# A change to a kernel

A Trainium2 kernel in Tile. Each change is traced through the code before it is run; then its result is given, and at the end why.

## The inputs

From the reference program:

~~~python
kernel_name = 'mk_adj_resnorm_d2_adj_512_8be6e3'
def setup_inputs(seed: int = 0):
    np.random.seed(seed)
    _w = jnp.asarray
    def _rec_inputs():
        import jax
        import jax.numpy as jnp
        _gk = jax.random.key(seed)
        x = -0.001547 + 1.001 * jax.random.normal(jax.random.fold_in(_gk, 1), (128, 128, 512), jnp.float32)
        _w = (1.0 + jnp.arange(128, dtype=jnp.float32)) ** -0.5
        _w = _w / _w.mean()
        _pij = jnp.clip(0.125 * _w[:, None] * _w[None, :], 0.0, 1.0)
        _a = jax.random.uniform(jax.random.fold_in(_gk, 2), (128, 128)) < _pij
        _a = jnp.logical_or(_a, jnp.swapaxes(_a, -1, -2))
        _a = jnp.logical_or(_a, jnp.eye(128, dtype=bool))
        _af = _a.astype(jnp.float32)
        _af = _af * jax.random.uniform(jax.random.fold_in(_gk, 3), (128, 128), jnp.float32, 0.05, 0.237401)
        adj = _af
        return x, adj
    x, adj = _rec_inputs()
    def _L0_gnn_setup():
        import jax, jax.numpy as jnp
        import numpy as np
        key = jax.random.key(seed)
        k1, k2, k3, k4 = jax.random.split(key, 4)
        B, D, N = (4, 128, 512)
        scale = 1.0 / np.sqrt(2 * D)
        x = jax.random.normal(k1, (B, D, N), dtype=jnp.float32)
        W1 = jax.random.normal(k2, (D, D), dtype=jnp.float32) * scale
        W2 = jax.random.normal(k3, (D, D), dtype=jnp.float32) * scale
        b = jax.random.normal(k4, (D,), dtype=jnp.float32) * scale
        return {'x': x, 'W1': W1, 'W2': W2, 'b': b}
    _L0_gnn_all = _L0_gnn_setup()
    _L0_gnn_in = {k: v for k, v in _L0_gnn_all.items() if k in ('b', )}
    del _L0_gnn_all
    def _L1_gnn_setup():
        import jax, jax.numpy as jnp
        import numpy as np
        B, N, D, H = (16, 1025, 512, 8)
        LN_EPS = 1e-05
        def _make_mask(key, n):
            n_proto = n - 1
            adj = jax.random.bernoulli(key, 0.03, (n_proto, n_proto)).astype(jnp.float32)
            adj = jnp.clip(adj + adj.T + jnp.eye(n_proto, dtype=jnp.float32), 0.0, 1.0)
            mask = jnp.zeros((n, n), dtype=jnp.float32)
            mask = mask.at[0, :].set(1.0).at[:, 0].set(1.0)
            mask = mask.at[1:, 1:].set(adj)
            return mask
        key = jax.random.key(seed)
        ks = jax.random.split(key, 7)
        s = 1.0 / np.sqrt(D)
        return {'x': jax.random.normal(ks[0], (B, N, D), dtype=jnp.float32), 'w_qkv': jax.random.uniform(ks[1], (D, 3 * D), dtype=jnp.float32, minval=-s, maxval=s), 'w_proj': jax.random.uniform(ks[2], (D, D), dtype=jnp.float32, minval=-s, maxval=s), 'b_proj': jnp.zeros((D,), dtype=jnp.float32), 'ln_gamma': jnp.ones((D,), dtype=jnp.float32), 'ln_beta': jnp.zeros((D,), dtype=jnp.float32), 'attn_mask': _make_mask(ks[3], N)}
    _L1_gnn_all = _L1_gnn_setup()
    _L1_gnn_in = {k: v for k, v in _L1_gnn_all.items() if k in ('w_qkv', 'w_proj', 'b_proj', 'ln_gamma', 'ln_beta', )}
    del _L1_gnn_all
    return {
        "x": x,
        "adj": adj,
        "L0_gnn_b": _L0_gnn_in["b"],
        "L1_gnn_w_qkv": _L1_gnn_in["w_qkv"],
        "L1_gnn_w_proj": _L1_gnn_in["w_proj"],
        "L1_gnn_b_proj": _L1_gnn_in["b_proj"],
        "L1_gnn_ln_gamma": _L1_gnn_in["ln_gamma"],
        "L1_gnn_ln_beta": _L1_gnn_in["ln_beta"],
    }
~~~

## The kernel

This version passes the check below.

~~~python
from contextlib import ExitStack
import concourse.bass as bass
import concourse.tile as tile
from concourse import mybir
from concourse.bass import ds, ts
from concourse.masks import make_identity
from concourse._compat import with_exitstack
F32 = mybir.dt.float32
AF = mybir.ActivationFunctionType
ALU = mybir.AluOpType
AX = mybir.AxisListType
@with_exitstack
def kernel_body(
    ctx: ExitStack,
    tc: tile.TileContext,
    x: bass.AP,
    adj: bass.AP,
    l0_b: bass.AP,
    w_qkv: bass.AP,
    w_proj: bass.AP,
    b_proj: bass.AP,
    ln_gamma: bass.AP,
    ln_beta: bass.AP,
    out: bass.AP,
):
    nc = tc.nc
    B, P, D = x.shape
    H = 8
    HD = D // H
    KC = D // P
    G = 4
    GT = G * P
    HT = GT // 2
    HE = D // 2
    NG = B // G
    NP = H // 2
    Q = 4
    QS = P // Q
    LA = 10
    EPS = 1e-5
    SCALE = HD ** -0.5
    const = ctx.enter_context(tc.tile_pool(name="const", bufs=1))
    sb = ctx.enter_context(tc.tile_pool(name="sb", bufs=1))
    small = ctx.enter_context(tc.tile_pool(name="small", bufs=4))
    dram = ctx.enter_context(tc.tile_pool(name="dram", bufs=3, space=bass.MemoryType.DRAM))
    psum = ctx.enter_context(tc.tile_pool(name="psum", bufs=1, space=bass.MemoryType.PSUM))
    pin = tc.keep_in_program_order
    def pe(*args, **kwargs):
        pin(nc.tensor.matmul(*args, **kwargs))
    def tt(eng, dst, a, b, op):
        pin(eng.tensor_tensor(dst, a, b, op))
    adj_sb = const.tile([P, P], F32, name="adj_sb")
    pin(nc.sync.dma_start(out=adj_sb, in_=adj))
    bias0 = const.tile([P, 1], F32, name="bias0")
    pin(nc.sync.dma_start(out=bias0, in_=l0_b.unsqueeze(1)))
    def broadcast(name, src):
        t = const.tile([P, D], F32, name=name)
        pin(nc.scalar.dma_start(out=t, in_=src.partition_broadcast(P)))
        return t
    be_bc = broadcast("be_bc", ln_beta)
    bp_bc = broadcast("bp_bc", b_proj)
    ga_bc = broadcast("ga_bc", ln_gamma)
    xs = {}
    FIRST = ("x", "x", "x", "x", "z", "z", "xr", "xr")
    def load(f):
        tag = FIRST[f] if f < len(FIRST) else "x"
        t = sb.tile([P, D], F32, tag=tag, name=f"x_{f}", bufs=4 if tag == "x" else 2)
        pin(nc.sync.dma_start(out=t, in_=x[f]))
        xs[f] = t
    def weight_load(w, src, col1, col2, cols, width):
        rows = src.rearrange("(d c p) e -> d p c e", d=2, p=P)
        for i, d, col in ((0, 0, col1), (3, 0, col2), (1, 1, col1), (2, 1, col2)):
            pin(
                nc.sync.dma_start(
                    out=w[:, i, :, ds(cols, width)], in_=rows[d, :, :, ds(col + cols, width)]
                )
            )
    def weight_sums(w, cols, width):
        t = w[:, :, :, ds(cols, width)]
        b11, b21, b22, b12 = (t[:, i] for i in range(4))
        tt(nc.gpsimd, t[:, 4], b12, b11, ALU.subtract)
        tt(nc.gpsimd, t[:, 6], b22, b12, ALU.subtract)
        tt(nc.gpsimd, t[:, 5], b22, t[:, 4], ALU.subtract)
        tt(nc.gpsimd, t[:, 3], b21, t[:, 5], ALU.subtract)
    WQK = [P, 7, 2, D]
    wqk = sb.tile(WQK, F32, tag="wqk", name="wqk")
    wv = const.tile([P, 7, 2, HE], F32, name="wv")
    wp = const.tile([P, 7, 2, HE], F32, name="wp")
    for f in range(4):
        load(f)
    weight_load(wqk, w_qkv, 0, D, 0, HE)
    load(4)
    weight_load(wqk, w_qkv, 0, D, HE, HE)
    for f in range(5, 8):
        load(f)
    ident = const.tile([P, P], F32, name="ident")
    make_identity(nc, ident)
    mhalf = const.tile([P, 1], F32, name="mhalf")
    pin(nc.gpsimd.memset(mhalf, -0.5))
    adjT = const.tile([P, P], F32, name="adjT")
    pt0 = psum.tile([P, P], F32, tag="po", name="pt0")
    pin(nc.tensor.transpose(pt0, adj_sb, ident))
    pin(nc.vector.tensor_copy(adjT, pt0))
    mask = const.tile([P, P], F32, name="mask")
    pin(nc.vector.tensor_scalar(mask, adj_sb, 0.0, -3.0e38, ALU.is_equal, ALU.mult))
    class Unit:
        def __init__(self, name, lefts, mm, out):
            self.name, self.lefts, self.mm, self.out = name, lefts, mm, out
            self.banks, self.snaps = {}, {}
        def product(self, i):
            bank, first = {1: (1, True), 6: (1, False), 7: (1, False), 2: (2, True),
                           5: (3, True), 3: (3, False), 4: (4, True)}[i]
            if first:
                self.banks[bank] = psum.tile(
                    [P, 2, HT], F32, tag=f"b{bank}", name=f"b{bank}_{self.name}"
                )
            self.mm(self.banks[bank], i - 1, self.lefts[i], first)
        def snap(self, k):
            t = sb.tile([P, 2, HT], F32, tag=f"u{k}", name=f"u{k}_{self.name}")
            pin(nc.scalar.copy(t, self.banks[1]))
            self.snaps[k] = t
        def result(self, half, col):
            bank, k = {(0, 0): (2, 1), (0, 1): (3, 2), (1, 0): (4, 3), (1, 1): (3, 3)}[half, col]
            pin(
                nc.vector.tensor_tensor(
                    self.out[half, col], self.banks[bank], self.snaps[k], ALU.add
                )
            )
    def left_sums(name, a11, a12, a21, a22):
        s = [
            sb.tile([P, 2, HT], F32, tag=f"{name[0]}s{k}", name=f"s{k}_{name}") for k in range(1, 5)
        ]
        return dict(zip((1, 2, 3, 4, 5, 6, 7), (a11, a12, s[3], a22, s[0], s[1], s[2]))), (
            (s[0], a21, a22, ALU.add),
            (s[1], s[0], a11, ALU.subtract),
            (s[2], a11, a21, ALU.subtract),
            (s[3], a12, s[1], ALU.subtract),
        )
    def run_sums(sums, eng=None):
        for dst, a, b, op in sums:
            tt(eng or nc.gpsimd, dst, a, b, op)
    def weight_stationary(w, cols):
        def mm(bank, i, left, first):
            for k in range(2):
                for c in range(2):
                    pe(
                        bank[:, k],
                        lhsT=w[:, i, c, ds(cols + k * P, P)],
                        rhs=left[:, c],
                        start=first and k == 0 and c == 0,
                        stop=True,
                        skip_group_check=True,
                    )
        return mm
    def tokens_stationary(w):
        def mm(bank, i, left, first):
            for k in range(2):
                for c in range(2):
                    pe(
                        bank[:, k],
                        lhsT=left[:, c, ts(k, P)],
                        rhs=w[:, i, c],
                        start=first and k == 0 and c == 0,
                        stop=True,
                        skip_group_check=True,
                    )
        return mm
    NC = 6
    stat_of = {}
    def bn(src, mv, k):
        st = small.tile([P, 6], F32, tag="st", name=f"st_{k}_{mv.name}")
        pin(nc.vector.bn_stats(st, src))
        pin(nc.vector.bn_aggr(mv[:, k], st))
    def finish_stats(mv, keys):
        n = len(keys)
        if n == 0:
            return
        sh = small.tile([P, NC], F32, tag="sh", name=f"sh_{mv.name}")
        pin(nc.vector.tensor_scalar(sh[:, :n], mv[:, :n, 0], -1.0, None, ALU.mult))
        rs = small.tile([P, NC], F32, tag="rs", name=f"rs_{mv.name}")
        pin(nc.gpsimd.tensor_scalar(rs[:, :n], mv[:, :n, 1], EPS, None, ALU.add))
        tt(nc.gpsimd, rs[:, :n], rs[:, :n], mhalf.to_broadcast([P, n]), ALU.pow)
        tt(nc.gpsimd, sh[:, :n], sh[:, :n], rs[:, :n], ALU.mult)
        for k, key in enumerate(keys):
            stat_of[key] = rs[:, k : k + 1], sh[:, k : k + 1]
    def normalize(dst, src, key):
        rs, sh = stat_of.pop(key)
        pin(nc.scalar.activation(dst, src, AF.Identity, bias=sh, scale=rs))
    pas, rr, x1s, xts, x1T, spill = {}, {}, {}, {}, {}, {}
    def l0_mm(f, tag="pa"):
        pas[f] = psum.tile([P, D], F32, tag=tag, name=f"pa_{f}")
        pe(pas[f], lhsT=adjT, rhs=xs[f], start=True, stop=True)
    def l0_max(f):
        amax = small.tile([P, 1], F32, tag="amax", name=f"amax_{f}")
        pin(nc.vector.tensor_reduce(amax, pas.pop(f), AX.X, ALU.max))
        rr[f] = small.tile([P, 1], F32, tag="r", name=f"r_{f}")
        pin(nc.vector.tensor_scalar(rr[f], amax, bias0, 0.0, ALU.add, ALU.max))
    def l0_add(f):
        pin(nc.scalar.activation(xs[f], xs[f], AF.Identity, bias=rr.pop(f)))
    def l0_norm(f):
        if f == 2 * G - 1:
            x1s[f] = sb.tile([P, KC, P], F32, tag="pT", name=f"x1_{f}").rearrange("p c b -> p (c b)")
        else:
            x1s[f] = sb.tile([P, D], F32, tag="x1", name=f"x1_{f}", bufs=2)
        normalize(x1s[f], xs.pop(f), ("y", f))
    def l0_transpose(f):
        g, j = divmod(f, G)
        if j == 0:
            xts[g] = sb.tile([P, Q, KC, G, QS], F32, tag="xt", name=f"xt_{g}")
        pin(
            nc.vector.transpose(
                xts[g][:, :, :, j].rearrange("p q c b -> p c q b"),
                x1s[f].rearrange("p (c q a) -> p c q a", c=KC, q=Q),
            )
        )
    def l0_transpose_pe(f):
        g, j = divmod(f, G)
        if j == 0:
            x1T[g] = sb.tile([P, KC, G, Q, QS], F32, tag="x1T", name=f"x1T_{g}", bufs=2)
        ps = psum.tile([P, KC, P], F32, tag=f"pss{j % 2}", name=f"pt_{f}")
        for c in range(KC):
            pin(nc.tensor.transpose(ps[:, c], x1s[f][:, ts(c, P)], ident))
        pin(nc.scalar.copy(x1T[g][:, :, j].rearrange("p c i b -> p c (i b)"), ps))
    def l0_move(g, part):
        if part == 0:
            x1T[g] = sb.tile([P, KC, G, Q, QS], F32, tag="x1T", name=f"x1T_{g}", bufs=2)
        for i in range(2 * part, 2 * part + 2):
            for q in range(Q):
                pin(
                    nc.sync.dma_start(
                        out=x1T[g][ds(q * QS, QS), :, :, i], in_=xts[g][ds(i * QS, QS), q]
                    )
                )
    def l0_spill(f):
        t = x1s.pop(f)
        tt(nc.gpsimd, t, t, be_bc, ALU.add)
        spill[f] = dram.tile([P, D], F32, tag="spill", name=f"spill_{f}", bufs=24)
        pin(nc.sync.dma_start(out=spill[f], in_=t))
    x_lefts, qk, vs = {}, {}, {}
    def x_sums(g):
        t = x1T.pop(g).rearrange("p c j i b -> p c (j i b)")
        blocks = [t[:, ds(2 * d, 2), ds(h * HT, HT)] for h in range(2) for d in range(2)]
        x_lefts[g], sums = left_sums(f"x_{g}", *blocks)
        return sums
    def qk_unit(g, q):
        for h in range(2):
            qk[g, q, h] = sb.tile([P, 2, 2, HT], F32, tag="qk", name=f"qk_{g}_{q}_{h}", bufs=6)
        out = {(h, c): qk[g, q, h][:, c] for h in range(2) for c in range(2)}
        return Unit(f"qk_{g}_{q}", x_lefts[g], weight_stationary(wqk, 2 * q * P), out)
    def v_unit(g):
        for h in range(2):
            vs[g, h] = sb.tile([P, 2, D], F32, tag="v", name=f"v_{g}_{h}", bufs=3)
        out = {(h, c): vs[g, h][:, :, ds(c * HE, HE)] for h in range(2) for c in range(2)}
        return Unit(f"v_{g}", x_lefts.pop(g), tokens_stationary(wv), out)
    pss, prob, psums, pT, pos, oT = {}, {}, {}, {}, {}, {}
    def place(b):
        g, j = divmod(b, G)
        return g, j // 2, j % 2
    def scores(b):
        g, h, jj = place(b)
        pss[b] = [
            psum.tile([P, NP, P], F32, tag=f"pss{par}", name=f"pss{par}_{b}") for par in range(2)
        ]
        for pr in range(NP):
            for par in range(2):
                t = qk[g, pr // 2, h][ds(par * HD, HD), :, pr % 2, ts(jj, P)]
                pe(pss[b][par][:, pr], lhsT=t[:, 0], rhs=t[:, 1], start=True, stop=True)
    def softmax_max(b):
        s = sb.tile([P, 2, NP, P], F32, tag="s", name=f"s_{b}")
        for par in range(2):
            pin(
                nc.vector.scalar_tensor_tensor(
                    s[:, par],
                    pss[b][par],
                    SCALE,
                    mask.unsqueeze(1).to_broadcast([P, NP, P]),
                    ALU.mult,
                    ALU.add,
                )
            )
        del pss[b]
        prob[b] = s.rearrange("p a h m -> p (a h) m")
        nmax = small.tile([P, H], F32, tag="nmax", name=f"nmax_{b}")
        pin(nc.vector.tensor_reduce(nmax, prob[b], AX.X, ALU.max, negate=True))
        return nmax
    def softmax_exp(b, nmax):
        psums[b] = small.tile([P, H], F32, tag="sums", name=f"sums_{b}")
        for i in range(H):
            pin(
                nc.scalar.activation(
                    prob[b][:, i],
                    prob[b][:, i],
                    AF.Exp,
                    bias=nmax[:, i : i + 1],
                    accum_out=psums[b][:, i : i + 1],
                )
            )
    def softmax_div(b):
        rec = small.tile([P, H], F32, tag="rec", name=f"rec_{b}")
        pin(nc.vector.reciprocal(rec, psums.pop(b)))
        p = prob[b]
        tt(nc.vector, p, p, rec.unsqueeze(2).to_broadcast([P, H, P]), ALU.mult)
    def prob_transpose(b):
        u = sb.tile([P, Q, H, QS], F32, tag="pu", name=f"pu_{b}")
        pin(
            nc.vector.transpose(
                u.rearrange("p q h b -> p h q b"),
                prob.pop(b).rearrange("p h (q a) -> p h q a", q=Q),
            )
        )
        return u
    def prob_move(b, u):
        hop = dram.tile([Q, QS, Q, H * QS], F32, tag="hop", name=f"hop_{b}")
        pin(
            nc.sync.dma_start(
                out=hop.rearrange("i a q f -> (i a) (q f)"), in_=u.rearrange("p q h b -> p (q h b)")
            )
        )
        pT[b] = sb.tile([P, Q, H, QS], F32, tag="pT", name=f"pT_{b}")
        for q in range(Q):
            pin(
                nc.sync.dma_start(
                    out=pT[b][ds(q * QS, QS)].rearrange("a i h b -> a i (h b)"),
                    in_=hop[:, :, q].rearrange("i a f -> a i f"),
                )
            )
    def attend(b):
        g, h, jj = place(b)
        v, t = vs[g, h], pT.pop(b)
        pos[b] = psum.tile([P, NP, P], F32, tag="po", name=f"po_{b}")
        for pr in range(NP):
            for par in range(2):
                pe(
                    pos[b][ds(par * HD, HD), pr],
                    lhsT=v[:, jj, ds((2 * pr + par) * HD, HD)],
                    rhs=t[:, :, par * NP + pr],
                    start=True,
                    stop=True,
                )
    def attend_copy(b):
        g, h, jj = place(b)
        if jj == 0:
            oT[g, h] = sb.tile([P, KC, HT], F32, tag="oT", name=f"oT_{g}_{h}", bufs=3)
        pin(nc.scalar.copy(oT[g, h][:, :, ts(jj, P)], pos.pop(b)))
    o_lefts, os_ = {}, {}
    def o_sums(g):
        blocks = [oT[g, h][:, ds(2 * d, 2)] for h in range(2) for d in range(2)]
        o_lefts[g], sums = left_sums(f"o_{g}", *blocks)
        run_sums(sums)
    def o_unit(g):
        for h in range(2):
            os_[g, h] = sb.tile([P, 2, D], F32, tag="o", name=f"o_{g}_{h}", bufs=3)
        out = {(h, c): os_[g, h][:, :, ds(c * HE, HE)] for h in range(2) for c in range(2)}
        return Unit(f"o_{g}", o_lefts.pop(g), tokens_stationary(wp), out)
    def last_load():
        w = sb.tile(WQK, F32, tag="wqk", name="wlast")[:, :2].rearrange("p a b e -> p (a b) e")
        pin(nc.sync.dma_start(out=w, in_=w_proj.rearrange("(c p) e -> p c e", p=P)))
        return w
    def last_project(b, w):
        g, h, jj = place(b)
        pp = psum.tile([P, D], F32, tag="pa", name=f"pp_{b}")
        for c in range(KC):
            pe(pp, lhsT=oT[g, h][:, c, ts(jj, P)], rhs=w[:, c], start=c == 0, stop=c == KC - 1)
        if jj == 0:
            t = sb.tile([P, 2, 2, HT], F32, tag="qk", name=f"o_{g}_{h}", bufs=6)
            os_[g, h] = t.rearrange("p a b e -> p a (b e)")
        return pp
    zs, xr = {}, {}
    def o_of(b):
        g, h, jj = place(b)
        return os_[g, h][:, jj]
    def tail_bias(b):
        if place(b)[0] < NG - 1:
            tt(nc.gpsimd, o_of(b), o_of(b), bp_bc, ALU.add)
    def tail_reload(b):
        tag, bufs = ("xr", 2) if b < B - 2 * G else ("x", 4)
        xr[b] = sb.tile([P, D], F32, tag=tag, name=f"xr_{b}", bufs=bufs)
        pin(nc.sync.dma_start(out=xr[b], in_=spill.pop(b)))
    def tail_inner(b):
        tag = "z" if b < B - 2 * G or b % 2 else "x1"
        zs[b] = sb.tile([P, D], F32, tag=tag, name=f"z_{b}", bufs=2)
        normalize(zs[b], o_of(b), ("o", b))
    def tail_residual(b, eng):
        tt(eng, zs[b], zs[b], ga_bc, ALU.mult)
        tt(eng, zs[b], zs[b], o_of(b), ALU.add)
        tt(eng, zs[b], zs[b], xr.pop(b), ALU.add)
    def tail_outer(b):
        z = zs.pop(b)
        normalize(z, z, ("z", b))
        pin(nc.sync.dma_start(out=out[b], in_=z))
    units = {-3: (qk_unit, 0, 0), -2: (qk_unit, 0, 1), -1: (v_unit, 0)}
    for g in range(1, NG):
        units[G * (g - 1)] = (qk_unit, g, 0)
        units[G * (g - 1) + 2] = (qk_unit, g, 1)
        units[G * (g - 1) + 3] = (v_unit, g)
    for g in range(NG - 1):
        units[G * (g + 1) + 1] = (o_unit, g)
    l0_at = {s: [s + LA] for s in range(-1, B - LA)}
    l0_at.update({-8: [0], -7: [1], -6: [2], -5: [3], -4: [4], -3: [5, 6, 7], -2: [8]})
    l0_banks = {6: "pss0", 7: "po"}
    tail_at = {b + 2 * G - 1: [b] for b in range(B - 3 * G + 2)}
    tail_at.update(
        {
            B - 4: [B - 11, B - 10],
            B - 3: [B - 9],
            B - 2: [B - 4, B - 6],
            B - 1: [B - 3, B - 5],
            B: [B - 2, B - 8],
            B + 1: [B - 1, B - 7],
        }
    )
    ok = lambda b: 0 <= b < B
    before = None
    for s in range(-8, B + 4):
        g, j = divmod(s, G)
        fs, ns = l0_at.get(s, []), l0_at.get(s - 1, [])
        cur = None
        if s == -3:
            xsums = x_sums(0)
        if s in units:
            make, *which = units[s]
            cur = make(*which)
        ta, tb, tcs = (tail_at.get(t, []) for t in (s, s - 1, s - 2))
        mv = small.tile([P, NC, 2], F32, tag="mv", name=f"mv_{s + LA}")
        keys = []
        late = j == 3
        def transposes():
            for n in ns:
                if n >= G:
                    l0_transpose(n)
        def add_beta():
            for n in ns:
                l0_spill(n)
        if s == B - 5:
            wlast = last_load()
        if s == -5:
            weight_load(wv, w_qkv, 2 * D, 2 * D + HE, 0, HE)
        if s == -4:
            weight_load(wp, w_proj, 0, HE, 0, HE)
        if ok(s):
            scores(s)
        for f in fs:
            l0_mm(f, l0_banks.get(f, "pa"))
        if before:
            before.snap(3)
            before.result(1, 1)
        for b in tcs:
            tail_outer(b)
        if s == -3:
            load(8)
            load(9)
        elif s > -3 and fs and ok(fs[-1] + 2):
            load(fs[-1] + 2)
        for b in ta:
            tail_reload(b)
        for n in ns:
            l0_norm(n)
            if n < G:
                l0_transpose_pe(n)
        for b in tb:
            tail_inner(b)
        if s == -7:
            weight_sums(wqk, 0, HE)
        if s == -5:
            weight_sums(wqk, HE, HE)
        if s == -3:
            weight_sums(wv, 0, HE)
        if s == -1:
            weight_sums(wp, 0, HE)
        if ok(s):
            nmax = softmax_max(s)
        if s == -3:
            run_sums(xsums, nc.vector)
        if before:
            before.result(1, 0)
        if j == 0 and 0 < g + 1 < NG:
            run_sums(xsums[2:3])
        for b in ta:
            tail_bias(b)
        for b in tb:
            tail_residual(b, nc.gpsimd if s < B else nc.vector)
        if cur:
            cur.product(1)
            cur.snap(1)
            cur.product(2)
        if ok(s):
            softmax_exp(s, nmax)
        if cur:
            cur.result(0, 0)
        for f in fs:
            l0_max(f)
            l0_add(f)
        if not late:
            transposes()
        if before:
            before.product(3)
            before.result(0, 1)
        if j == 0 and 0 < g + 1 < NG:
            run_sums(xsums[3:])
        if j == 2 and 0 < g + 2 < NG:
            l0_move(g + 2, 0)
        if not late:
            add_beta()
        if ok(s - 1):
            attend(s - 1)
            attend_copy(s - 1)
            if s > B - G:
                pp = last_project(s - 1, wlast)
        if j == 0 and 0 <= g - 1 < NG - 1:
            o_sums(g - 1)
        if cur:
            cur.product(6)
            cur.snap(2)
            cur.product(5)
        for b in ta:
            if b < B - G:
                bn(o_of(b), mv, len(keys))
                keys.append(("o", b))
        if ok(s):
            softmax_div(s)
            u = prob_transpose(s)
            prob_move(s, u)
        if j == 2 and 0 < g + 2 < NG:
            l0_move(g + 2, 1)
        if s > B - G and ok(s - 1):
            tt(nc.vector, o_of(s - 1), pp, bp_bc, ALU.add)
            bn(o_of(s - 1), mv, len(keys))
            keys.append(("o", s - 1))
        if late:
            transposes()
        if cur:
            cur.product(4)
            cur.product(7)
        for b in tb:
            bn(zs[b], mv, len(keys))
            keys.append(("z", b))
        for f in fs:
            bn(xs[f], mv, len(keys))
            keys.append(("y", f))
        if j == 3 and 0 < g + 2 < NG:
            xsums = x_sums(g + 2)
            run_sums(xsums[:2])
        if late:
            add_beta()
        finish_stats(mv, keys)
        before = cur
_INS = [
    "x",
    "adj",
    "L0_gnn_b",
    "L1_gnn_w_qkv",
    "L1_gnn_w_proj",
    "L1_gnn_b_proj",
    "L1_gnn_ln_gamma",
    "L1_gnn_ln_beta",
]
_OUTS = [((128, 128, 512), "float32")]
def kernel(**inputs):
    import numpy as _np
    import concourse.bacc as _bacc
    import concourse.tile as _tile
    from concourse import mybir as _mybir
    from concourse.bass_utils import run_bass_kernel_spmd as _run
    nc = _bacc.Bacc("TRN2", target_bir_lowering=False, num_devices=1)
    arrays, args = {}, []
    for name in _INS:
        a = _np.ascontiguousarray(inputs[name])
        arrays[f"in_{name}_dram"] = a
        args.append(
            nc.dram_tensor(
                f"in_{name}_dram", a.shape, _mybir.dt.from_np(a.dtype), kind="ExternalInput"
            ).ap()
        )
    for i, (shape, dtype) in enumerate(_OUTS):
        dt = _mybir.dt.from_np(_np.dtype(dtype))
        args.append(nc.dram_tensor(f"out_{i}_dram", shape, dt, kind="ExternalOutput").ap())
    with _tile.TileContext(nc) as tc:
        kernel_body(tc, *args)
    r = _run(nc, [arrays], core_ids=[0])
    got = tuple(r.results[0][f"out_{i}_dram"] for i in range(len(_OUTS)))
    return got[0]
~~~

## The check

Each version is built for the chip and then run in the instruction-level simulator with its race detector on. The run must end, and the outputs must be finite and agree with the reference within bounds. A version can fail by a data race, a semaphore race, a deadlock, NaN or inf, wrong values, a read of memory that it has not written, or a refusal by the build. The simulator fills memory that was never written with NaN and refuses most reads of bytes that still belong to an earlier tile. Tile gives a tile its slot at its first write; tiles of one tag take their slots in the order in which the code first writes them, while other ready work may be reordered; a deadlock over slots is found when the kernel is built.

## Change 1, to the kernel above

~~~diff
--- before.py
+++ after.py
@@ -53,19 +53,16 @@
     pin(nc.sync.dma_start(out=adj_sb, in_=adj))
     bias0 = const.tile([P, 1], F32, name="bias0")
     pin(nc.sync.dma_start(out=bias0, in_=l0_b.unsqueeze(1)))
-    def broadcast(name, src):
+    def broadcast(queue, name, src):
         t = const.tile([P, D], F32, name=name)
-        pin(nc.scalar.dma_start(out=t, in_=src.partition_broadcast(P)))
+        pin(queue.dma_start(out=t, in_=src.partition_broadcast(P)))
         return t
-    be_bc = broadcast("be_bc", ln_beta)
-    bp_bc = broadcast("bp_bc", b_proj)
-    ga_bc = broadcast("ga_bc", ln_gamma)
     xs = {}
     FIRST = ("x", "x", "x", "x", "z", "z", "xr", "xr")
-    def load(f):
+    def load(f, queue=nc.sync):
         tag = FIRST[f] if f < len(FIRST) else "x"
         t = sb.tile([P, D], F32, tag=tag, name=f"x_{f}", bufs=4 if tag == "x" else 2)
-        pin(nc.sync.dma_start(out=t, in_=x[f]))
+        pin(queue.dma_start(out=t, in_=x[f]))
         xs[f] = t
     def weight_load(w, src, col1, col2, cols, width):
         rows = src.rearrange("(d c p) e -> d p c e", d=2, p=P)
@@ -87,12 +84,14 @@
     wv = const.tile([P, 7, 2, HE], F32, name="wv")
     wp = const.tile([P, 7, 2, HE], F32, name="wp")
     for f in range(4):
-        load(f)
+        load(f, nc.sync if f % 2 else nc.scalar)
+    be_bc = broadcast(nc.scalar, "be_bc", ln_beta)
     weight_load(wqk, w_qkv, 0, D, 0, HE)
     load(4)
+    load(5)
     weight_load(wqk, w_qkv, 0, D, HE, HE)
-    for f in range(5, 8):
-        load(f)
+    load(6)
+    load(7)
     ident = const.tile([P, P], F32, name="ident")
     make_identity(nc, ident)
     mhalf = const.tile([P, 1], F32, name="mhalf")
@@ -198,10 +197,9 @@
     def l0_add(f):
         pin(nc.scalar.activation(xs[f], xs[f], AF.Identity, bias=rr.pop(f)))
     def l0_norm(f):
-        if f == 2 * G - 1:
-            x1s[f] = sb.tile([P, KC, P], F32, tag="pT", name=f"x1_{f}").rearrange("p c b -> p (c b)")
-        else:
-            x1s[f] = sb.tile([P, D], F32, tag="x1", name=f"x1_{f}", bufs=2)
+        tag = {2: "pu", 3: "s", 6: "pu", 7: "pT"}.get(f, "x1")
+        bufs = 2 if tag == "x1" else 1
+        x1s[f] = sb.tile([P, D], F32, tag=tag, name=f"x1_{f}", bufs=bufs)
         normalize(x1s[f], xs.pop(f), ("y", f))
     def l0_transpose(f):
         g, j = divmod(f, G)
@@ -238,7 +236,7 @@
         pin(nc.sync.dma_start(out=spill[f], in_=t))
     x_lefts, qk, vs = {}, {}, {}
     def x_sums(g):
-        t = x1T.pop(g).rearrange("p c j i b -> p c (j i b)")
+        t = x1T[g].rearrange("p c j i b -> p c (j i b)")
         blocks = [t[:, ds(2 * d, 2), ds(h * HT, HT)] for h in range(2) for d in range(2)]
         x_lefts[g], sums = left_sums(f"x_{g}", *blocks)
         return sums
@@ -388,16 +386,35 @@
         z = zs.pop(b)
         normalize(z, z, ("z", b))
         pin(nc.sync.dma_start(out=out[b], in_=z))
-    units = {-3: (qk_unit, 0, 0), -2: (qk_unit, 0, 1), -1: (v_unit, 0)}
+    for f, tag in enumerate(("pa", "po", "b3", "b4")):
+        l0_mm(f, tag)
+    mv0 = [small.tile([P, NC, 2], F32, tag="mv", name=f"mv_first_{k}") for k in range(2)]
+    for f in range(G):
+        l0_max(f)
+        l0_add(f)
+        if f > 0:
+            bn(xs[f - 1], mv0[(f - 1) // 2], (f - 1) % 2)
+        if f == 2:
+            finish_stats(mv0[0], [("y", 0), ("y", 1)])
+    bn(xs[3], mv0[1], 1)
+    finish_stats(mv0[1], [("y", 2), ("y", 3)])
+    weight_sums(wqk, 0, HE)
+    for f in range(2):
+        l0_norm(f)
+        l0_transpose_pe(f)
+    units = {-2: (qk_unit, 0, 0), -1: (qk_unit, 0, 1), 0: (v_unit, 0)}
     for g in range(1, NG):
-        units[G * (g - 1)] = (qk_unit, g, 0)
+        units[G * (g - 1) + (g == 1)] = (qk_unit, g, 0)
         units[G * (g - 1) + 2] = (qk_unit, g, 1)
         units[G * (g - 1) + 3] = (v_unit, g)
     for g in range(NG - 1):
         units[G * (g + 1) + 1] = (o_unit, g)
-    l0_at = {s: [s + LA] for s in range(-1, B - LA)}
-    l0_at.update({-8: [0], -7: [1], -6: [2], -5: [3], -4: [4], -3: [5, 6, 7], -2: [8]})
-    l0_banks = {6: "pss0", 7: "po"}
+    left_at = {units_at: g for units_at, (make, g, *q) in units.items() if q == [0] and g > 0}
+    l0_at = {s: [s + LA] for s in range(B - LA)}
+    l0_at.update({-2: [4, 5, 6, 7], -1: [8, 9]})
+    l0_banks = {5: "po", 6: "pss0", 7: "pss1", 9: "po"}
+    move_at = {G * (g - 2) + 2: g for g in range(2, NG)}
+    move_at[-1] = 1
     tail_at = {b + 2 * G - 1: [b] for b in range(B - 3 * G + 2)}
     tail_at.update(
         {
@@ -411,69 +428,67 @@
     )
     ok = lambda b: 0 <= b < B
     before = None
-    for s in range(-8, B + 4):
+    for s in range(-2, B + 4):
         g, j = divmod(s, G)
         fs, ns = l0_at.get(s, []), l0_at.get(s - 1, [])
+        if s == -2:
+            xsums = x_sums(0)
         cur = None
-        if s == -3:
-            xsums = x_sums(0)
         if s in units:
             make, *which = units[s]
             cur = make(*which)
         ta, tb, tcs = (tail_at.get(t, []) for t in (s, s - 1, s - 2))
         mv = small.tile([P, NC, 2], F32, tag="mv", name=f"mv_{s + LA}")
         keys = []
-        late = j == 3
+        late = j == 3 and s > 0
         def transposes():
             for n in ns:
-                if n >= G:
-                    l0_transpose(n)
+                l0_transpose(n)
         def add_beta():
             for n in ns:
                 l0_spill(n)
         if s == B - 5:
             wlast = last_load()
-        if s == -5:
-            weight_load(wv, w_qkv, 2 * D, 2 * D + HE, 0, HE)
-        if s == -4:
-            weight_load(wp, w_proj, 0, HE, 0, HE)
-        if ok(s):
+        if s > 0 and ok(s):
             scores(s)
-        for f in fs:
-            l0_mm(f, l0_banks.get(f, "pa"))
+        if s > -2:
+            for f in fs:
+                l0_mm(f, l0_banks.get(f, "pa"))
         if before:
             before.snap(3)
             before.result(1, 1)
         for b in tcs:
             tail_outer(b)
-        if s == -3:
-            load(8)
-            load(9)
-        elif s > -3 and fs and ok(fs[-1] + 2):
+        if s < 0:
+            load(12 + 2 * s)
+            load(13 + 2 * s)
+        elif fs and ok(fs[-1] + 2):
             load(fs[-1] + 2)
+        if s == -2:
+            weight_load(wv, w_qkv, 2 * D, 2 * D + HE, 0, HE)
+        if s == -1:
+            weight_load(wp, w_proj, 0, HE, 0, HE)
+            ga_bc = broadcast(nc.sync, "ga_bc", ln_gamma)
+            bp_bc = broadcast(nc.sync, "bp_bc", b_proj)
         for b in ta:
             tail_reload(b)
         for n in ns:
             l0_norm(n)
-            if n < G:
-                l0_transpose_pe(n)
         for b in tb:
             tail_inner(b)
-        if s == -7:
-            weight_sums(wqk, 0, HE)
-        if s == -5:
+        if s == -2:
+            for n in range(2):
+                l0_spill(n)
             weight_sums(wqk, HE, HE)
-        if s == -3:
+        if s == -1:
             weight_sums(wv, 0, HE)
-        if s == -1:
+        if s == 2:
             weight_sums(wp, 0, HE)
-        if ok(s):
+        if s > 0 and ok(s):
             nmax = softmax_max(s)
-        if s == -3:
-            run_sums(xsums, nc.vector)
         if before:
             before.result(1, 0)
-        if j == 0 and 0 < g + 1 < NG:
+        if s in left_at:
             run_sums(xsums[2:3])
         for b in ta:
             tail_bias(b)
@@ -483,7 +498,16 @@
             cur.product(1)
             cur.snap(1)
             cur.product(2)
-        if ok(s):
+        if s == -2:
+            for n in range(2, G):
+                l0_norm(n)
+                l0_transpose_pe(n)
+            run_sums(xsums, nc.vector)
+            for f in fs:
+                l0_mm(f, l0_banks.get(f, "pa"))
+            for n in range(2, G):
+                l0_spill(n)
+        if s > 0 and ok(s):
             softmax_exp(s, nmax)
         if cur:
             cur.result(0, 0)
@@ -495,10 +519,14 @@
         if before:
             before.product(3)
             before.result(0, 1)
-        if j == 0 and 0 < g + 1 < NG:
+        if s == 0:
+            scores(0)
+            nmax = softmax_max(0)
+            softmax_exp(0, nmax)
+        if s in left_at:
             run_sums(xsums[3:])
-        if j == 2 and 0 < g + 2 < NG:
-            l0_move(g + 2, 0)
+        if s in move_at:
+            l0_move(move_at[s], 0)
         if not late:
             add_beta()
         if ok(s - 1):
@@ -520,8 +548,8 @@
             softmax_div(s)
             u = prob_transpose(s)
             prob_move(s, u)
-        if j == 2 and 0 < g + 2 < NG:
-            l0_move(g + 2, 1)
+        if s in move_at:
+            l0_move(move_at[s], 1)
         if s > B - G and ok(s - 1):
             tt(nc.vector, o_of(s - 1), pp, bp_bc, ALU.add)
             bn(o_of(s - 1), mv, len(keys))
@@ -537,8 +565,8 @@
         for f in fs:
             bn(xs[f], mv, len(keys))
             keys.append(("y", f))
-        if j == 3 and 0 < g + 2 < NG:
-            xsums = x_sums(g + 2)
+        if s + 1 in left_at:
+            xsums = x_sums(left_at[s + 1])
             run_sums(xsums[:2])
         if late:
             add_beta()
~~~

### Trace

1. The hunks, in order.
 - `broadcast` gains a queue, and `load` gains one too. The three early broadcasts are removed.
 - x_0 and x_2 load on scalar, x_1 and x_3 on sync. `be_bc` follows on scalar, and load(5) moves ahead of the second wqk half.
 - `l0_norm`: frames 2, 3, 6, 7 take tags pu, s, pu, pT; the others take x1 with two slots.
 - `x_sums` no longer pops `x1T[g]`.
 - A prologue runs frames 0..3 in PSUM tags pa, po, b3, b4, with two mv tiles, wqk sums, and norm plus PE transpose of 0 and 1.
 - `units`, `left_at`, `l0_at`, `l0_banks` and `move_at` shift, and the loop starts at -2.
 - In the loop, weight loads, `ga_bc`/`bp_bc`, sums, spills, scores(0) and moves are repositioned.

2. Schedule by hand. Units are -2: qk(0,0), -1: qk(0,1), 0: v(0), 1: qk(1,0), 2: qk(1,1), 3: v(1), 4: qk(2,0), 5: o(0). `units[G*(g-1) + (g==1)]` gives 1 for g=1, which collides with nothing. `left_at` keeps entries whose trailing list is [0] with g>0, so it is {1:1, 4:2, 8:3, ...}; v and o units give an empty list. l0 is -2: 4..7, -1: 8,9, 0: 10, 1: 11, up to s=117: 127. Loads are 8,9 / 10,11 / 12 / 13 and so on, so no frame is missed.

3. Does the prologue write everything it reads? `l0_mm(f)` uses `adjT` and `xs[0..3]`, all written above. pt0 in po is read by the copy to adjT before pa_1 takes po. Statistics: f=1 writes mv0[0] column 0, f=2 writes column 1 and finishes it; f=3 and the trailing `bn(xs[3], mv0[1], 1)` fill mv0[1]. `finish_stats` reads `mv[:, :2]` only. `stat_of` holds keys 0..3 before their norms.

4. Are x1T[0]'s halves ready when qk(0,0) starts? `x_sums(0)` at s=-2 only builds views and tiles. `product(1)` and `product(2)` use a11 and a12, tokens 0..255, that is frames 0 and 1, already copied. Then `for n in range(2, G)` writes frames 2 and 3 through `x1T[g]`, which needs the entry still in the dict; dropping the pop supplies that. `run_sums(xsums, nc.vector)` follows, and products 6, 5, 4, 7 come after it. No unwritten byte is read.

5. PSUM: b1..b4, pa, po, pss0, pss1 are eight 2 KiB banks. At s=-2 pt_2 and pt_3 reuse pss0/pss1 after the copies of pt_0 and pt_1; then pa_4 (pa), pa_5 (po), pa_6 (pss0), pa_7 (pss1) wait for pa_0, pa_1 and the copies of pt_2 and pt_3. The old pa_2 in b3 and pa_3 in b4 are drained by `l0_max` before product 5 and product 4. Each `Unit` bank begins with `start=True` on its first matmul, which clears the bank's bits as the Trainium skill's PSUM page states, so the l0 leftovers do not add in. Nothing else starts in b3 between product 5 and the delayed product 3.

6. Borrowed slots. x1_2 (pu) and x1_3 (s) are spilled at s=-2. x1_6 (pu) and x1_7 (pT) are normed at -1, transposed, and spilled at -1 because `late` is false there. s_0, pu_0 and pT_0 come at s=0, after those spills. Each needs 2 KiB in a 4 KiB slot, so space does not grow. x1_4 and x1_5 take the slots of x1_0 and x1_1, spilled at -2; x1_8 and x1_9 follow x1_4 and x1_5, spilled at -1.

7. The x tag has four slots: x_0..3, 8, 9, 10, 11, 12. load(12) at s=0 needs x_8's slot, but `l0_norm(8)` stands after load(12) in the code. Is this a slot deadlock? Norm(8) is on scalar. It waits for statistics of s=-1 and for x1_4's spill, a sync DMA issued at s=-1, ahead of load(12). No sync work behind load(12) feeds it, so no cycle. Could pinning be one order across engines, which would block it? In the passing code xr_118 at s=124 needs xr_116's slot (two slots), whose reader `tail_residual(116)` stands later in the same trip. That inversion builds, so the same shape here is accepted. From load(13) on, the release comes one trip earlier.

8. Group 1 moves: at s=-1 `transposes()` writes xt_1 for 4..7, then `l0_move(1, 0)` and `(1, 1)`. xt_2 begins at s=0 with 8 and 9, after both moves. Frame 11 is transposed at s=2 before `l0_move(2, 0)` in that trip. x1T_2 needs x1T_0, last read by v(0)'s product 4 at s=0.

9. Left-sum tiles, one slot each. x_1's first two sums are at the end of s=0, after v(0)'s products 5 and 6. The third is at s=1, after v(0)'s product 7 at s=0. The fourth is at s=1 after `before.product(3)`. qk(1,0) reads the third in product 7 later in s=1, and the fourth at s=2. Each order holds.

10. Is scores(0) early? It reads qk[0,0,0] and qk[0,1,0], both halves. The last piece is `before.result(0, 1)` of qk(0,1) at s=0, directly above the `if s == 0:` block. nmax is set there before `softmax_exp`, and `softmax_div(0)` follows. attend(0) at s=1 needs v_0_0: (0,0) is written at s=0, (0,1) at s=1 before attend.
 The qk tag has six slots; the seventh tile, qk_1_1_0, is first written at s=2, and qk_0_0_0 was last read by scores(1) at s=1. v has three: v_1_1 at s=4 needs v_0_0, last read by attend(1) at s=2.

11. Weights: wqk columns 0..255 are summed before the loop, 256..511 at s=-2 ahead of qk(0,1) at -1. wv is loaded at -2, summed at -1, used at 0. wp is loaded at -1, summed at 2, used at 5. `ga_bc` and `bp_bc` are set at -1, first used at s=8 and s=7. `be_bc` is loaded before the first spill. `spill` holds at most 16 tiles at a time. Moving loads to scalar is legal, since DMAs issue from SP, ACT or Pool.

12. Weighing: every moved read has its writer ahead, and every slot reuse has a release that does not depend on the waiting instruction. The riskiest new access is load(12) taking x_8's slot; it closes through `l0_norm(8)`, whose own inputs all precede load(12) on sync. The forecast is a pass, the remaining doubt being a slot cycle at the start.

Verdict before the run: it passes the check (chance of passing: 88 in 100).

### Result

The version passed the check. It also gave the right result on a Trainium2 chip.

## Why change 1 passed

A near version read memory that it had not written, or went out of bounds:

~~~text
RuntimeError: Attempt to read data for sbuf tensor qk_0_1_0_320 (id: 72) accessed memory that's uninitialized
~~~

From that version to this one:

~~~diff
--- before.py
+++ after.py
@@ -450,5 +450,5 @@
         if s == B - 5:
             wlast = last_load()
-        if ok(s):
+        if s > 0 and ok(s):
             scores(s)
         if s > -2:
@@ -485,5 +485,5 @@
         if s == 2:
             weight_sums(wp, 0, HE)
-        if ok(s):
+        if s > 0 and ok(s):
             nmax = softmax_max(s)
         if before:
@@ -508,5 +508,5 @@
             for n in range(2, G):
                 l0_spill(n)
-        if ok(s):
+        if s > 0 and ok(s):
             softmax_exp(s, nmax)
         if cur:
@@ -520,4 +520,8 @@
             before.product(3)
             before.result(0, 1)
+        if s == 0:
+            scores(0)
+            nmax = softmax_max(0)
+            softmax_exp(0, nmax)
         if s in left_at:
             run_sums(xsums[3:])
~~~

The tightest place is `scores(0)`. It reads `qk[0, 0, 0]` and `qk[0, 1, 0]`, taking `t[:, 0]` (query) and `t[:, 1]` (key). Change 1 runs qk(0,1) at s=-1. A unit leaves most results to the next trip: `before.result(1, 1)`, `before.result(1, 0)`, and last `before.product(3)` with `before.result(0, 1)`. That last call writes the key half of `qk_0_1_0` in trip s=0. At s=-1 only `cur.result(0, 0)`, the query half, was written.

The near version called `scores(s)` at the top of s=0. Its matmuls for pairs 2 and 3 then read the unwritten key half, and the message names `qk_0_1_0_320` as uninitialized. No dependency could help, because the write came later in program order.

This version guards the three early calls with `s > 0` and places `scores(0)`, `softmax_max(0)` and `softmax_exp(0, nmax)` directly after `before.result(0, 1)`. For s=1 the top position is safe, since `qk_0_1_0` is complete. The original kernel ran qk(0,1) at s=-2, so all its parts were written by s=-1.

The rule, that a read needs an earlier write in program order, comes from the code and the message. The chip run also gave the right result.

The trace in hindsight. The forecast was right. Step 10 decided it: it found that `before.result(0, 1)` of qk(0,1) is the last piece and stands directly above the `if s == 0:` block. Step 12 named `load(12)` as the riskiest access, while the near run shows `scores(0)` to be the place that breaks. Step 7 supported that load partly by comparison with `xr_118` waiting on `xr_116`; the successful build settles the doubt about a slot cycle.

To carry over. When a software-pipelined unit is moved one trip later, list which of its results are written only in the following trip, and check that the first consumer stands after the last of them in that trip.
